# A change to a kernel

A Trainium2 kernel in raw Bass. Each change is traced through the code before it is run; then its result is given, and at the end why.

## The inputs

The reference program's inputs, by name, type and shape:

~~~text
x: float32 [8, 256, 512]
ctx_2048: float32 [8, 256, 512]
mask_BxS2_bk0: bool [8, 256]
L0_xattn_q_w: float32 [512, 512]
L0_xattn_q_b: float32 [512]
L0_xattn_k_w: float32 [512, 512]
L0_xattn_k_b: float32 [512]
L0_xattn_v_w: float32 [512, 512]
L0_xattn_v_b: float32 [512]
L0_xattn_k_img_w: float32 [512, 512]
L0_xattn_k_img_b: float32 [512]
L0_xattn_v_img_w: float32 [512, 512]
L0_xattn_v_img_b: float32 [512]
L0_xattn_o_w: float32 [512, 512]
L0_xattn_o_b: float32 [512]
L0_xattn_norm_q_w: float32 [512]
L0_xattn_norm_k_w: float32 [512]
L0_xattn_norm_k_img_w: float32 [512]
L0_ffn_gate_weight: float32 [64, 512]
L0_ffn_w_gate: float32 [64, 512, 192]
L0_ffn_w_up: float32 [64, 512, 192]
L0_ffn_w_down: float32 [64, 192, 512]
L1_ffn_gate_w: float32 [1408, 512]
L1_ffn_up_w: float32 [1408, 512]
L1_ffn_down_w: float32 [512, 1408]
L1_ffn_gate_s: float32 [1408]
L1_ffn_up_s: float32 [1408]
L1_ffn_down_s: float32 [512]
~~~

## The kernel

This version passes the check below. Parts that the changes do not touch are left out, as marked.

~~~python
from contextlib import ExitStack
import numpy as np
import concourse.bass as bass
from concourse import mybir
F32 = mybir.dt.float32
F32R = mybir.dt.float32r
F16 = mybir.dt.float16
I32 = mybir.dt.int32
U32 = mybir.dt.uint32
U8 = mybir.dt.uint8
ALU = mybir.AluOpType
ACT = mybir.ActivationFunctionType
AX = mybir.AxisListType
P = 128
B, S, D = 8, 256, 512
T = B * S
NT = T // P
TPB = S // P
DC = D // P
NH, HD = 16, 32
HG = P // HD
E, K, I = 64, 8, 192
NBLK = T * K // P + E
GB = 4
NTAB = NBLK + 2 * GB
IB = I - P
NWB = 3
WORDS, WORDS_AT = 3, (1, 9, 17, 25)
F, FC = 1408, 1408 // P
# ... lines 30 to 32 left out
class Steps:
    def __init__(self, nc, ctx, name, names, lag=4):
        self.sem, self.names, self.lag, self.at = ctx.enter_context(nc.semaphore(name)), names, lag, 0
# ... lines 36 to 39 left out
        self.at = (self.at + 1) % len(self.names)
        ins.then_inc(self.sem, 1)
    def value(self, unit, name):
# ... lines 43 to 48 stand in the diff
    def __init__(self, nc, ctx, name, eng=None):
        self.sem, self.n, self.eng = ctx.enter_context(nc.semaphore(name)), 0, eng
    def __call__(self, ins):
# ... lines 52 to 58 stand in the diff
    with ExitStack() as ctx:
        sb = lambda name, shape, dt=F32: ctx.enter_context(nc.sbuf_tensor(name, shape, dt))
        ps = lambda name, shape, dt=F32: ctx.enter_context(nc.psum_tensor(name, shape, dt))
        sem = lambda name: ctx.enter_context(nc.semaphore(name))
        with ExitStack() as arriving:
# ... lines 64 to 71 stand in the diff
        kms, qms, krs, qrs = sb("kms", [P, 2]), sb("qms", [P, 2]), sb("krs", [P, 1]), sb("qrs", [P, 1])
        eps, minus_half, mean_w = sb("rms_eps", [P, 1]), sb("p_minus_half", [P, 1]), sb("mean_w", [P, P])
        pk, pv, pkT, pqT = [ps(n, [P, D]) for n in ("pk", "pv", "pkT", "pqT")]
# ... lines 75 to 77 left out
        s_rows, s_o, s_id, s_mean_w, s_eps, s_apart = sem("p_rows"), sem("p_o"), sem("p_id"), sem("p_mean_w"), sem("p_eps"), sem("p_apart")
        s_high, s_low, s_mean, s_centred, s_qw = sem("p_w_high"), sem("p_w_low"), sem("p_mean"), sem("p_centred"), sem("p_qw")
        peK, peV, peQ = [Steps(nc, ctx, "p_pe" + n, [n]) for n in "kvq"]
        peKT, peQT = [Steps(nc, ctx, "p_pe" + n, [n]) for n in ("kT", "qT")]
        dveC, dveX, dveV = Steps(nc, ctx, "p_dveC", ["low"]), Steps(nc, ctx, "p_dveX", ["low"]), Steps(nc, ctx, "p_dveV", ["vb"])
        dveK, dveQ = Steps(nc, ctx, "p_dveK", ["kb", "kr"]), Steps(nc, ctx, "p_dveQ", ["qb", "qr", "qn"])
        dveS = Steps(nc, ctx, "p_dveS", ["stats", "mv"])
        actC, actX = Steps(nc, ctx, "p_actC", ["high"]), Steps(nc, ctx, "p_actX", ["high"])
        actK, actQ = Steps(nc, ctx, "p_actK", ["sq", "sd", "kn"]), Steps(nc, ctx, "p_actQ", ["sq", "sd"])
        actKT, actQT = Steps(nc, ctx, "p_actKT", ["kT"]), Steps(nc, ctx, "p_actQT", ["qT"])
        poolR = Steps(nc, ctx, "p_poolR", ["var", "rstd"])
        block = ctx.enter_context(nc.Block())
# ... lines 90 to 92 left out
        @block.sync
        def _(eng):
            def weights(w):
                for n in range(2):
                    half = slice(n * DC // 2, (n + 1) * DC // 2)
                    eng.dma_start(raw_w[:, w, half, :], wT_in[w][:, half, :]).then_inc(s_w[w][n], 16)
            def context(t):
                peV.wait(eng, t - CBUF, "v")
                eng.dma_start(raw_c[:, t % CBUF, :, :], ctxT_in[t, :, :, :]).then_inc(s_c[t % CBUF], 16)
            def tokens(n):
# ... lines 103 to 109 left out
                eng.dma_start(x_at(n, raw_x, raw_c), xT_in[t, :, :, :]).then_inc(s_xT[t // (NT - 1)], 16)
            def residual(n):
                eng.dma_start(X[:, 4 * n:4 * n + 4, :],
                              x_in.rearrange("(n t p) d -> n p t d", p=P, t=4)[n]).then_inc(s_x[n], 16)
# ... lines 114 to 116 left out
            three = scratch[:, 1:4, :]
            eng.dma_start(three, rows_in[0:3, :].unsqueeze(0).to_broadcast([P, 3, D])).then_inc(s_rows, 16)
            context(1)
            eng.dma_start(two[:, :, :], rows_in[3:5, :].unsqueeze(0).to_broadcast([P, 2, D])).then_inc(s_rows, 16)
            tokens(0)
            residual(0)
            eng.dma_start(o_row, rows_in[5:6, :].to_broadcast([P, D])).then_inc(s_o, 16)
# ... lines 124 to 131 left out
        @block.gpsimd
        def _(eng):
            poolR.start(eng)
            eng.memset(minus_half[:, :], -0.5).then_inc(s_eps, 1)
            eng.memset(eps[:, :], RMS_EPS).then_inc(s_eps, 1)
            eng.memset(mean_w[:, :], 1.0 / D).then_inc(s_mean_w, 1)
            eng.memset(ident[:, :], 0.0).then_inc(s_id, 1)
            eng.wait_ge(s_id, 1)
            eng.affine_select(out=ident[:, :], in_=ident[:, :], compare_op=ALU.not_equal, fill=1.0, base=0,
                              pattern=[[-1, P]], channel_multiplier=1).then_inc(s_id, 1)
            eng.wait_ge(s_eps, 2)
            eng.wait_ge(s_o, 16)
            for t in tiles:
                dveS.wait(eng, t, "mv")
                poolR.done(eng.tensor_scalar_add(rstd[:, t:t + 1], mv[:, t % 2, 1:2], LN_EPS), "var")
                poolR.wait(eng, t, "var")
                poolR.done(eng.tensor_tensor(rstd[:, t:t + 1], rstd[:, t:t + 1], minus_half[:, :], ALU.pow), "rstd")
                eng.tensor_tensor(X[:, t, :], X[:, t, :], o_row, ALU.add)
        @block.tensor
        def _(eng):
            for x in (peK, peV, peQ, peKT, peQT):
                x.start(eng)
            def products(psum, high, low, w, first, ready):
                for c in range(DC):
                    if first:
# ... lines 157 to 163 left out
            def k(t):
                actC.wait(eng, t, "high")
                actK.wait(eng, t - 1, "kn")
# ... lines 167 to 170 left out
            def q(t):
                actX.wait(eng, t, "high")
                dveQ.wait(eng, t - 2, "qn")
                peQ.done(products(pq[t % 2], x_at(t, xh, ch), x_at(t, xl, cl), 0, t == 0, lambda: dveX.wait(eng, t, "low")), "q")
            def turn_k(t):
# ... lines 176 to 188 stand in the diff
                for c in range(DC):
                    eng.wait_ge(s_w[0][c * 2 // DC], 16)
                    m = eng.matmul(pq[1][:, :], mean_w[:, :], raw_w[:, 0, c, :], start=c == 0, stop=c == DC - 1)
                m.then_inc(s_mean, 1)
                eng.wait_ge(s_id, 2)
            for s in range(NT - 1):
                k(s)
                v(s)
                if s == 0:
                    mean()
# ... lines 199 to 213 left out
        @block.scalar
        def _(eng):
# ... lines 216 to 240 left out
            def k_normed(t):
                deviation(actK, t, dveK, "kb", pk[:, :], kms)
                dveK.wait(eng, t, "kr")
                peKT.wait(eng, t - 1, "kT")
# ... lines 245 to 248 left out
                turned(actQT, t, peQT, "qT", qT, pqT, tile[t])
# ... lines 250 to 279 left out
        def _(eng):
# ... lines 281 to 310 left out
            def q_normed(t):
# ... lines 312 to 314 left out
                peQT.wait(eng, t - 1, "qT")
                dveQ.done(eng.scalar_tensor_tensor(qn, pq[t % 2][:, :], qrs[:, 0:1], w_row, ALU.mult, ALU.mult), "qn")
# ... lines 317 to 328 left out
            for s in range(NT - 1):
# ... lines 330 to 337 left out
                if s == 0:
                    eng.scalar_tensor_tensor(w_row, qn, -HD ** -0.5, w_row, ALU.mult, ALU.mult).then_inc(s_qw, 1)
# ... lines 340 to 363 left out
    return [s_qw, s_mean, s_centred, s_high, s_low, s_mean_w, s_eps, s_id, s_o, s_rows] + [x.sem for x in (peK, peV, peQ, peKT, peQT, dveC, dveX, dveV, dveK, dveQ, dveS, actC, actX, actK, actQ, actKT, actQT, poolR)]
def attend(nc, a, used_up, qT, kT, V, Wraw, Wo, ident, y_dram, ffn_gu, ffn_d):
    GH, PAIR, UNITS = range(HG), 2, B * DC
# ... lines 367 to 370 left out
    with ExitStack() as ctx:
        sb = lambda name, shape, dt=F32: ctx.enter_context(nc.sbuf_tensor(name, shape, dt))
        ps = lambda name, shape, dt=F32: ctx.enter_context(nc.psum_tensor(name, shape, dt))
# ... lines 374 to 385 left out
        zero, s_zero, s_rest = sb("zero", [P, D]), ctx.enter_context(nc.semaphore("a_zero")), ctx.enter_context(nc.semaphore("a_rest"))
        s_words = ctx.enter_context(nc.semaphore("a_words"))
        HIGHS, LOWS = range(8, 8 + DC), range(12, 12 + DC)
        s_wo, s_high = ctx.enter_context(nc.semaphore("a_wo")), ctx.enter_context(nc.semaphore("a_wo_high"))
        block = ctx.enter_context(nc.Block())
        @block.sync
        def _(eng):
            eng.dma_start(Wraw[:, :, :], a["attn_wT"][3]).then_inc(s_wo, 16)
# ... lines 394 to 402 left out
            eng.dma_start(ffn_d, a["ffn_dT"].rearrange("p f d -> p (f d)")).then_inc(s_words, 16)
# ... lines 404 to 411 left out
        def _(eng):
            for x in (peS, peT, peO):
                x.start(eng)
            def scores(s):
                u, x, b, g = place_of(s)
                actE.wait(eng, s - 2, "E")
                for h in range(TPB):
                    for i in range(PAIR):
                        rows = bass.ts(x * PAIR + i, HD)
# ... lines 421 to 450 left out
        def _(eng):
            for x in (dveM, dveR, dveT):
                x.start(eng)
            for s in slots:
                if s < SLOTS:
                    peS.wait(eng, s, "S")
                    actE.wait(eng, s - BUFS, "E")
                    dveM.done(eng.tensor_reduce(low[:, s % BUFS, :, :], pS[s % 2][:, :, :, :], axis=AX.X, op=ALU.min), "M")
                r = s - 1
                if 0 <= r < SLOTS:
                    actE.wait(eng, r, "E")
# ... lines 462 to 473 left out
        def _(eng):
            for x in (actE, actT, actO):
                x.start(eng)
            for s in slots:
# ... lines 478 to 492 left out
                if s in HIGHS:
                    eng.wait_ge(s_wo, 16)
                    eng.activation(Wo[0][:, s - HIGHS[0], :], Wraw[:, s - HIGHS[0], :], ACT.Copy).then_inc(s_high, 1)
                if s % PAIRS == 0 and 0 <= s // PAIRS - 3 < UNITS:
                    u = s // PAIRS - 3
                    peO.wait(eng, u, "O")
                    actO.done(eng.activation(qT[:, u % DC, bass.ts(u // DC, S)], pO[u % 2][:, :], ACT.Copy), "O")
        @block.gpsimd
        def _(eng):
            poolN.start(eng)
            eng.memset(zero[:, :], 0.0).then_inc(s_zero, 1)
            for s in range(SLOTS):
                dveR.wait(eng, s, "R")
                for i in range(PAIR):
                    w = prob[:, s % BUFS, i, :, :]
                    poolN.done(eng.tensor_tensor(w, w, inv[:, s % BUFS, i, :].unsqueeze(2).to_broadcast([P, TPB, S]), ALU.mult), f"N{i}")
                if s in LOWS:
                    c = s - LOWS[0]
                    eng.wait_ge(s_high, c + 1)
                    eng.tensor_tensor(Wo[1][:, c, :], Wraw[:, c, :], Wo[0][:, c, :].bitcast(F32), ALU.subtract)
def by_unit(eng, one, n, unroll, peel):
    assert (n - peel) % unroll == 0 and peel % unroll == 0
    with eng.Fori(0, (n - peel) // unroll) as i:
        for u in range(unroll):
# ... lines 517 to 523 stand in the diff
        sb = lambda name, shape, dt=F32: ctx.enter_context(nc.sbuf_tensor(name, shape, dt))
        ps = lambda name, shape, dt=F32: ctx.enter_context(nc.psum_tensor(name, shape, dt))
# ... lines 526 to 532 stand in the diff
        s_r, s_h, s_half, s_apart = sem("r_r"), [sem(f"r_h{i}") for i in range(HBUF)], sem("r_half"), sem("r_apart")
        peO, peH, peL = Steps(nc, ctx, "r_peO", ["o"]), Steps(nc, ctx, "r_peH", ["hT"]), Steps(nc, ctx, "r_peL", ["l"])
        dveO, dveX = Steps(nc, ctx, "r_dveO", ["oTl"]), Steps(nc, ctx, "r_dveX", ["x", "stats", "mv"])
        dveS = Steps(nc, ctx, "r_dveS", ["shift"])
        dveB = Steps(nc, ctx, "r_dveB", ["l", "top", "rest", "mask", "cum"])
        actO, actH, actT = Steps(nc, ctx, "r_actO", ["oTh"]), Steps(nc, ctx, "r_actH", ["h"]), Steps(nc, ctx, "r_actT", ["hT"])
        pool = Steps(nc, ctx, "r_pool", ["var", "rstd"])
        block = ctx.enter_context(nc.Block())
        @block.sync
        def _(eng):
            eng.dma_start(Wr[:, :, :], a["router_wT"]).then_inc(s_r, 16)
            for t in tiles:
                actH.wait(eng, t, "h")
                eng.dma_start(h_dram[bass.ts(t, P), :], h[:, t % HBUF, :]).then_inc(s_h[t % HBUF], 16)
            for s in s_h:
                eng.wait_ge(s, 16 * NT // HBUF)
        @block.gpsimd
# ... lines 550 to 559 left out
        @block.tensor
        def _(eng):
            for x in (peO, peH, peL):
                x.start(eng)
            def project_out(t):
                dveO.wait(eng, t, "oTl")
                dveX.wait(eng, t - 2, "x")
                for c in range(DC):
                    for n, (l, r) in enumerate(THREE):
                        m = eng.matmul(po[t % 2][:, :], oT[l][:, t % 2, c, :], Wo[r][:, c, :],
                                       start=c == 0 and n == 0, stop=c == DC - 1 and n == 2)
                peO.done(m, "o")
            def turn(t):
# ... lines 573 to 579 stand in the diff
                dveB.wait(eng, t - 2, "l")
                for c in range(DC):
                    m = eng.matmul(pl[t % 2][:, :], hT[:, t % 2, c, :], Wr[:, c, :], start=c == 0, stop=c == DC - 1)
# ... lines 583 to 592 left out
        @block.scalar
        def _(eng):
            for x in (actO, actH, actT):
                x.start(eng)
            def high(t):
                peO.wait(eng, t - 2, "o")
                actO.done(eng.activation(oT[0][:, t % 2, :, :], qT[:, :, bass.ts(t, P)], ACT.Copy), "oTh")
            def norm(t):
                dveS.wait(eng, t, "shift")
                peH.wait(eng, t - HBUF, "hT")
                if t >= HBUF:
                    eng.wait_ge(s_h[t % HBUF], t // HBUF * 16)
                actH.done(eng.activation(h[:, t % HBUF, :], X[:, t, :], ACT.Identity, bias=lnp[:, t % 2, 1:2], scale=lnp[:, t % 2, 0:1]), "h")
            def turned(t):
                peH.wait(eng, t, "hT")
# ... lines 608 to 674 left out
def place(nc, a, W, Wgu, ffn_gu, s_ffn, L, mask16, cum16, m8, slot8, w8, blk_tok, endb, blk_tab, tab_dram):
    ROUND = 1.5 * 2.0 ** 23
    with ExitStack() as ctx:
        sb = lambda name, shape, dt=F32: ctx.enter_context(nc.sbuf_tensor(name, shape, dt))
        ps = lambda name, shape, dt=F32: ctx.enter_context(nc.psum_tensor(name, shape, dt))
        sem = lambda name: ctx.enter_context(nc.semaphore(name))
        before, ones16 = sb("before", [P, P], F16), sb("ones16", [P, P], F16)
# ... lines 682 to 692 left out
        both, part = key, key[:, :, :].bitcast(I32)
# ... lines 694 to 702 left out
        block = ctx.enter_context(nc.Block())
        @block.gpsimd
        def _(eng):
# ... lines 706 to 723 left out
            eng.tensor_tensor(marked[:, :, :], mask16[:, :, :], order[:, :].unsqueeze(1).to_broadcast([P, NT, E]), ALU.mult).then_inc(s_mark, 1)
        @block.tensor
        def _(eng):
            peL.start(eng)
            eng.wait_ge(s_signs, 1)
            eng.matmul(pcnt[:, :], ones16[:, :], cum16[:, NT - 1, :], start=True, stop=True).then_inc(s_count, 1)
# ... lines 730 to 759 left out
        def _(eng):
            for n in range(NWB):
                W.load(eng, n, n, W.s_landing[n])
            eng.dma_start(Wgu[:, :, :, :].rearrange("p n c f -> p (n c f)").bitcast(F32), ffn_gu).then_inc(s_ffn, 16)
# ... lines 764 to 769 left out
            eng.dma_start(blk_tab[0:1, :], tab_dram.rearrange("(o b) v -> o (b v)", o=1)).then_inc(s_tab2, 16)
            eng.wait_ge(s_tab2, 48)
        @block.vector
        def _(eng):
# ... lines 774 to 776 left out
            eng.tensor_tensor(L[:, :, :], L[:, :, :], m8[:, :, 0:1].to_broadcast([P, NT, E]), ALU.subtract).then_inc(s_sub, 1)
# ... lines 778 to 861 left out
class ExpertWeights:
    def __init__(self, nc, ctx, both, a):
        sb = lambda name, shape, dt=F32: ctx.enter_context(nc.sbuf_tensor(name, shape, dt))
        sem = lambda name: both.enter_context(nc.semaphore(name))
# ... lines 866 to 872 left out
    def load(self, eng, n, buf, landing):
        eng.dma_start(self.raw_gu[:, bass.ds(buf * DC, DC), :], self.a["exp_gu"][n]).then_inc(landing, 16)
        eng.dma_start(self.raw_d[:, bass.ds(buf * 2, 2), :], self.a["exp_d"][n]).then_inc(landing, 16)
# ... lines 876 to 900 left out
def used_groups(eng, endb):
    end = eng.value_load(endb[0:1, E - 1:E], min_val=T * K // P, max_val=NBLK)
    return eng.snap((end + GB - 1) // GB, min_val=T * K // P // GB, max_val=NBLK // GB)
def each_group(eng, begin, groups, one):
# ... lines 905 to 908 left out
    with eng.Fori(0, (NBLK // GB - least) // four) as n:
        first = eng.snap(n * four + least, min_val=least, max_val=NBLK // GB - four)
        with eng.If(first < groups):
            with eng.Fori(0, four) as j:
                i = eng.snap(first + j, min_val=least, max_val=NBLK // GB - 1)
                with eng.If(i < groups):
                    one(i)
def norm_scales(nc, ctx, name, eng, link, mv, lnp, s_var, s_root):
    link(eng.tensor_scalar_add(mv[:, :, 1], mv[:, :, 1], LN_EPS))
    eng.sem_inc(s_var, 1)
# ... lines 919 to 936 stand in the diff
        px, pg, ph, py = [[ps(f"m_{n}{i}", [P, D]) for i in range(2)] for n in ("x", "g", "h", "y")]
        s_g, s_apart = [sem(f"m_g{u}") for u in range(GB)], sem("m_apart")
        s_y, s_clear = [sem(f"m_y{u}") for u in range(2)], sem("m_clear")
        held = spares[:, :, :].rearrange("p i (n d) -> p (i n) d", d=D)
        rounds = [range(WORDS * r, min(WORDS * (r + 1), FC)) for r in range(len(WORDS_AT))]
        s_words, dveD = [sem(f"m_words{r}") for r in range(len(rounds))], Steps(nc, ctx, "m_dveD", ["words"])
        peX, peG = Steps(nc, ctx, "m_peX", ["xT"]), Steps(nc, ctx, "m_peG", ["g"])
        peH, peY = Steps(nc, ctx, "m_peH", ["hT"]), Steps(nc, ctx, "m_peY", ["y"])
# ... lines 945 to 949 left out
        raw_rows = [W.raw_gu[:, :, :].rearrange("p c f -> p (c f)")[:, bass.ts(n, D)] for n in range(NWB * DC * 2 * I // D)] + [W.raw_d[:, n, :] for n in range(NWB * 2)]
# ... lines 951 to 954 left out
        def entry(eng, b):
            e = eng.value_load(blk_tab[0:1, bass.ds((b + 2) * 2, 1)], min_val=0, max_val=E - 1)
            return e, eng.snap(e % NWB, min_val=0, max_val=NWB - 1)
        def begun(eng, b, most=E - NWB):
            return eng.value_load(blk_tab[0:1, bass.ds((b + 2) * 2 + 1, 1)], min_val=0, max_val=most)
        def split_next(eng, e, first, part):
            with eng.If(e > 0):
                n = e + (NWB - 1)
                peY.wait(eng, first - 1, "y")
                part(eng, n, n % NWB)
        @block.sync
        def _(eng):
            def one(b, u):
                e = begun(eng, b)
                actY.wait(eng, b, "y")
                eng.dma_start(y_dram[bass.ts(b, P), :], y[:, u % 2, :]).then_inc(s_y[u % 2], 16)
# ... lines 971 to 989 left out
            for r, chunks in enumerate(rounds):
                if r > 0:
                    dveD.wait(eng, chunks[0] - 1, "words")
                for n, f in enumerate(chunks):
                    eng.dma_start(held[:, n, :], ffn_d[:, bass.ts(f, D)]).then_inc(s_words[r], 16)
# ... lines 995 to 1002 left out
            eng.sem_inc(s_over, 1)
        @block.gpsimd
        def _(eng):
# ... lines 1006 to 1008 left out
            def gather(i, u, half):
                if u == 0:
                    poolI.wait(eng, i, "idx")
                peX.wait(eng, (i - 1) * GB + u, "xT")
                apart(eng, s_apart)
                eng.indirect_dma_start(xg[:, u, :].bitcast(F32), None, h_dram, bass.IndirectOffsetOnAxis(ap=idx[half][:, u:u + 1], axis=0)).then_inc(s_g[u], 16)
# ... lines 1015 to 1031 left out
            with eng.Fori(0, (NBLK // GB - least) // four) as n:
                first = eng.snap(n * four + least, min_val=least, max_val=NBLK // GB - four)
# ... lines 1034 to 1039 left out
            eng.wait_ge(W.s_low_gu, E)
            eng.wait_ge(W.s_low_d, E)
            for k in early:
# ... lines 1043 to 1045 left out
                for i in firsts:
# ... lines 1047 to 1053 left out
                    eng.indirect_dma_start(raw_rows[n % len(raw_rows)], None, y_dram, bass.IndirectOffsetOnAxis(ap=slot8[:, i, k:k + 1], axis=0)).then_inc(s_early[n % AHEAD], 16)
# ... lines 1055 to 1057 left out
        def _(eng):
# ... lines 1059 to 1066 left out
            def needs(b, e):
                return [(sem, eng.snap(value)) for sem, value in ((W.s_low_gu, e + 1), (dveX.sem, dveX.value(b, "xTl")))]
            def gate_up(b, u, e, buf, needed):
# ... lines 1070 to 1072 left out
                for c in range(DC):
                    for n, (l, r) in enumerate(THREE):
                        m = eng.matmul(pg[u % 2][:, 0:2 * I], xT[l][:, u % 2, c, :], W.gu[r][:, buf * DC + c, :],
                                       start=c == 0 and n == 0, stop=c == DC - 1 and n == 2)
                peG.done(m, "g")
            def turn_hidden(b, u):
# ... lines 1079 to 1081 left out
                eng.transpose(ph[par][:, 0:P].bitcast(F32R), hid_r[:, par, 0:P], identr[:, :])
                peH.done(eng.transpose(ph[par][0:IB, P:2 * P].bitcast(F32R), hid_r[:, par, P:I], identr[:, :]), "hT")
            def down(b, u, e, buf):
                par = u % 2
                W.ready_d(eng, e)
                dveT.wait(eng, b, "hTl")
                actY.wait(eng, b - 2, "y")
                (high, low), at = W.d, buf * 2
                for n, (left, right) in enumerate(((hidTm[:, par, 0, :], high[:, at, :]), (hidTm[:, par, 0, :], low[:, at, :]),
                                                   (hidTm[:, par, 1, :], high[:, at + 1, :]), (hidTm[:, par, 1, :], low[:, at + 1, :]),
# ... lines 1092 to 1098 stand in the diff
            e, buf = entry(eng, 0)
            gate_up(0, 0, e, buf, needs(0, e))
            def one(i, u, before, following):
# ... lines 1102 to 1118 left out
            def taken():
                return [(eng.snap(e, min_val=0, max_val=E - 1), eng.snap(buf, min_val=0, max_val=NWB - 1)) for e, buf in kept]
            used = used_groups(eng, endb)
# ... lines 1122 to 1124 left out
        @block.vector
        def _(eng):
# ... lines 1127 to 1130 left out
            def turned(b, u):
                actX.wait(eng, b, "xTh")
                peG.wait(eng, b - 2, "g")
                dveX.done(eng.tensor_tensor(xT[1][:, u % 2, :, :], px[u % 2][:, :].rearrange("p (c n) -> p c n", c=DC),
                                            xT[0][:, u % 2, :, :].bitcast(F32), ALU.subtract), "xTl")
            def hidden(b, u):
                actS.wait(eng, b, "silu")
                peH.wait(eng, b - 2, "hT")
                dveH.done(eng.tensor_tensor(hid[:, u % 2, :], pg[u % 2][:, I:2 * I], act_g[:, u % 2, :], ALU.mult), "h")
            def lows(b, u):
# ... lines 1141 to 1143 left out
                dveT.done(eng.tensor_tensor(hidTl[:, par, :], ph[par][:, 0:P], hidTm[:, par, 0, :].bitcast(F32), ALU.subtract), "hTc")
                dveT.done(eng.tensor_tensor(hidTm[IB:P, par, 1, :], ph[par][0:IB, P:2 * P], hidTm[0:IB, par, 1, :].bitcast(F32), ALU.subtract), "hTl")
            all_bits = Wgu[:, :, :, :].rearrange("p n c f -> p (n c f)").bitcast(I32)
# ... lines 1147 to 1153 stand in the diff
            dveB.done(eng.memset(low_bits[:, :], 0), "bits")
            dveD.done(eng.memset(held[:, WORDS, :].bitcast(I32), 0), "words")
            eng.wait_ge(s_ffn, 16)
            turned(0, 0)
            turned(1, 1)
            W.low_gu(eng, 1, 1)
            hidden(0, 0)
            W.low_d(eng, 1, 1)
            def one(b, u, before, first):
                turned(b + 2, u + 2)
                if first and u == 0:
                    W.low_gu(eng, 2, 2)
                e = begun(eng, b - 1)
                split_next(eng, before, b - 2, W.low_d)
                split_next(eng, e, b - 1, W.low_gu)
                hidden(b + 1, u + 1)
                lows(b, u)
                if first and u == 0:
                    W.low_d(eng, 2, 2)
                return e
            def blocks(i, first):
# ... lines 1175 to 1212 left out
        def _(eng):
            for x in (actX, actS, actT, actY):
                x.start(eng)
            def turned(b, u):
                peX.wait(eng, b, "xT")
# ... lines 1218 to 1223 left out
            def highs(b, u):
                peH.wait(eng, b, "hT")
# ... lines 1226 to 1233 left out
            def one(i, u, before, first):
                b = i * GB + u
                turned(b + 2, u + 2)
                if first and u == 0:
                    W.high_gu(eng, 2, 2)
                    W.high_d(eng, 2, 2)
                e = begun(eng, b - 1)
                split_next(eng, before, b - 2, W.high_d)
                split_next(eng, e, b - 1, W.high_gu)
                silu(b + 1, u + 1)
                highs(b, u)
                if not (first and u == 0):
                    out(b - 1, (u - 1) % GB, None if first and u < 3 else i * 32 + (u + 1) // 2 * 16)
# ... lines 1247 to 1249 left out
            W.high_gu(eng, 1, 1)
            W.high_d(eng, 1, 1)
            silu(0, 0)
            used = used_groups(eng, endb)
            def group(i, first):
                before = begun(eng, i * GB - 2)
                for u in range(GB):
                    before = one(i, u, before, first)
            group(0, True)
            each_group(eng, 1, used, lambda i: group(i, False))
# ... lines 1260 to 1266 stand in the diff
    ADDS = {0: 2, 1: 3, 2: 2, 3: 1, 4: 1, 8: 1}
    GATHERS = {1: 1, 2: 2, 3: 1, 4: 1, 5: 1, 6: 1, 7: 1}
    GATHERS_2, GATHERS_3 = {0: 2, 1: 2, 2: 2, 3: 1}, {4: 1, 5: 1, 6: 1, 7: 1, 8: 1, 9: 1, 10: 2}
    with ExitStack() as held_here:
        sb = lambda name, shape, dt=F32: held_here.enter_context(nc.sbuf_tensor(name, shape, dt))
        ps = lambda name, shape, dt=F32: held_here.enter_context(nc.psum_tensor(name, shape, dt))
        sem = lambda name: ctx.enter_context(nc.semaphore(name))
        Wdn = sb("ffn_d", [P, FC, D], F32R)
        hT = [sb(f"hT_{h}", [P, FC, S], F32R) for h in ("high", "low")]
        G = sb("G", [P, TPB, K, D])
        memT, mem = sb("memT_sb", [P, DC, S]), sb("mem_sb", [P, TPB, D])
# ... lines 1278 to 1289 stand in the diff
        prT = sb("mpT", [P, TPB, TPB, P])
        gs, us, ds_ = sb("gate_s", [P, FC]), sb("up_s", [P, FC]), sb("down_s", [P, D])
        gl, hid, o = sb("gl", [P, 2, S]), sb("f_hid", [P, 2, S]), sb("f_o", [P, TPB, D])
        ones, minus_half = sb("f_ones", [P, 1]), sb("minus_half", [P, TPB])
        odd_f, odd, exact = o[:, 0, :], sb("odd", [P, 1]), sb("exact", [1, 1], I32)
        px, py = [[ps(f"f_{n}{i}", [P, D]) for i in range(2)] for n in ("x", "y")]
        pgu, psc = [ps(f"f_g{i}", [P, D]) for i in range(GUB)], ps("f_sc", [P, TPB, S])
# ... lines 1297 to 1318 left out
        def _(eng):
# ... lines 1320 to 1323 left out
            def load(b):
                eng.dma_start(mem[:, :, :], a["mem"][:, bass.ts(b, TPB), :]).then_inc(s_mem, 16)
            load_T(0)
            eng.dma_start(open8[:, :, :], a["mask"].unsqueeze(0).to_broadcast([P, B, S])).then_inc(s_m, 16)
            added.wait(eng, 0, f"k{K - 2}_{TPB - 1}")
# ... lines 1329 to 1333 left out
            added.wait(eng, 0, f"k{K - 1}_{TPB - 1}")
            apart(eng, s_apart)
            eng.dma_start(Wdn[:, :, :].rearrange("p f d -> p (f d)").bitcast(F32), ffn_d).then_inc(s_ffn, 16)
# ... lines 1337 to 1339 left out
            def one(b, more, more2, late=0):
# ... lines 1341 to 1344 left out
                for i in TI:
                    dveY.wait(eng, b, f"o{i}")
                    eng.dma_start(out[bass.ts(b * TPB + i, P), :], o[:, i, :]).then_inc(s_o[i], 16)
# ... lines 1348 to 1351 left out
        def _(eng):
# ... lines 1353 to 1355 left out
            def gather(b, which):
                for i, k in which:
# ... lines 1358 to 1361 left out
                    eng.indirect_dma_start(G[:, i, k, :], None, y_dram,
                                           bass.IndirectOffsetOnAxis(ap=slot8[:, t, k:k + 1], axis=0)).then_inc(s_g[i][k], 16)
# ... lines 1364 to 1376 left out
            eng.wait_ge(s_over, 1)
# ... lines 1378 to 1404 left out
        def _(eng):
# ... lines 1406 to 1417 left out
            def keep_clock(times):
                for n in range(times):
                    eng.matmul(py[1][:, 0:S], ident[:, :], Wgu[:, 0, 0, 0:S].bitcast(F32), start=True, stop=True)
# ... lines 1421 to 1428 left out
            def turn_probs(b):
                for i in TI:
                    actC.wait(eng, b, f"e{i}")
                    for kt in range(TPB):
                        m = eng.transpose(ppT[:, i, bass.ts(kt, P)].bitcast(F32R), pr_r[:, i, bass.ts(kt, P)], identr[:, :])
# ... lines 1434 to 1439 left out
                        m = eng.matmul(px[i][:, :], prT[:, i, kt, :], mem[:, kt, :], start=kt == 0, stop=kt == TPB - 1)
                    peC.done(m, f"r{i}")
# ... lines 1442 to 1448 stand in the diff
            eng.wait_ge(s_odd, 1)
            eng.matmul(py[0][0:1, 0:1], odd[:, :], ones[:, :], start=True, stop=True).then_inc(s_sum, 1)
# ... lines 1451 to 1458 left out
            def gate_up(b, more, way, late):
                beside = {1: lambda: turn(b + 1, "x3T", "n"), 2: lambda: scores(b + 1), 4: lambda: turn_probs(b + 1), 6: lambda: read(b + 1)}
                for f in fs:
# ... lines 1462 to 1467 left out
                    for n in range(2):
                        for c in range(DC):
                            for part, x in enumerate(x4T):
                                m = eng.matmul(pgu[f % GUB][:, bass.ts(n, S)], Wgu[:, n, c, bass.ts(f, P)].bitcast(way), x[:, c, :].bitcast(way),
                                               start=c == 0 and part == 0, stop=c == DC - 1 and part == 1)
                    peG.done(m, f"g{f}")
            def down(b, more, way):
                eng.wait_ge(s_ffn, 32)
# ... lines 1476 to 1504 left out
        @block.vector
        def _(eng):
            for x in (dveA, dveC, dveH, dveY):
# ... lines 1508 to 1514 stand in the diff
                if k > 0:
                    dveA.wait(eng, b, f"k{k - 1}_{i}")
                eng.wait_ge(s_g[i][k], b * 16)
                dveA.done(eng.scalar_tensor_tensor(X[:, t, :], G[:, i, k, :], w8[:, t, k:k + 1], X[:, t, :], ALU.mult, ALU.add), f"k{k}_{i}")
            def moments(b, step, tag, last, written, st, m):
                for i in TI:
# ... lines 1521 to 1523 left out
                    step.done(eng.bn_stats(st[:, i, :], X[:, b * TPB + i, :]), f"st{tag}{i}")
# ... lines 1525 to 1595 left out
            for i in TI:
                added.wait(eng, 0, f"k{K - 1}_{i}")
# ... lines 1598 to 1645 left out
        def _(eng):
            for x in (actC, actG, actH):
                x.start(eng)
            eng.wait_ge(s_over, 1)
# ... lines 1650 to 1688 left out
            def one(b, more, more2, late=0):
                beside = {0: turned_3, 1: exps, 3: turned_probs}
                for f in fs:
# ... lines 1692 to 1696 left out
                    actG.done(eng.activation(gl[:, f % 2, :], pgu[f % GUB][:, 0:S], ACT.Silu, scale=gs[:, f:f + 1]), f"g{f}")
# ... lines 1698 to 1710 left out
def build(nc, a, out):
    h_dram = nc.dram_tensor("h_rows", (T, D), F32).ap()
    y_dram = nc.dram_tensor("y_rows", (NBLK * P, D), F32).ap()
    tab_dram = nc.dram_tensor("block_table", (NTAB, 2), I32).ap()
# ... lines 1715 to 1724 stand in the diff
        low_bits = sb("low_bits", [P, D], I32)
# ... lines 1726 to 1735 stand in the diff
        s_over = ctx.enter_context(nc.semaphore("s_over"))
        with ExitStack() as moe:
# ... lines 1738 to 1745 stand in the diff
    tok = f["ctx_2048"].reshape(NT, P, DC, P)
    mem = f["ctx_2048"].reshape(B, S, DC, P)
    down = f["L0_ffn_w_down"]
    gu = np.concatenate([f["L0_ffn_w_gate"], f["L0_ffn_w_up"]], axis=2)
    return {
        "x": f["x"].reshape(T, D),
        "xT": np.ascontiguousarray(f["x"].reshape(NT, P, DC, P).transpose(0, 3, 2, 1)),
        "ctxT": np.ascontiguousarray(tok.transpose(0, 3, 2, 1)),
        "attn_wT": np.stack([chunks(f["L0_xattn_" + n + "_w"].T) for n in ("q", "k_img", "v_img", "o")]),
        "rows": np.stack([f["L0_xattn_" + n] for n in ("norm_k_img_w", "q_b", "k_img_b", "v_img_b", "norm_q_w", "o_b")]),
        "router_wT": chunks(f["L0_ffn_gate_weight"].T),
        "exp_gu": np.ascontiguousarray(gu.reshape(E, DC, P, 2 * I).transpose(0, 2, 1, 3)),
        "exp_d": np.stack([down[:, 0:P], np.concatenate([down[:, P:I]] * 2, axis=1)], axis=2),
# ... lines 1759 to 1778 left out
~~~

## The check

Each version is built for the chip and then run in the instruction-level simulator with its race detector on. The run must end, and the outputs must be finite and agree with the reference within bounds. A version can fail by a data race, a semaphore race, a deadlock, NaN or inf, wrong values, a read of memory that it has not written, or a refusal by the build. The simulator fills memory that was never written with NaN and refuses most reads of bytes that still belong to an earlier tile.

## Change 1, to the kernel above

~~~diff
--- before.py
+++ after.py
@@ -43,6 +43,10 @@
         return (unit + self.lag) * len(self.names) + self.names.index(name) + 1
     def wait(self, eng, unit, name):
         eng.wait_ge(self.sem, self.value(unit, name))
+def two_names(nc, ctx, name, shape):
+    with ExitStack() as first:
+        rows = first.enter_context(nc.sbuf_tensor(name, shape, F32))
+    return rows, ctx.enter_context(nc.sbuf_tensor(name + "_r", shape, F32R))
 def apart(eng, sem):
     eng.sem_inc(sem, 1)
 class Chain:
@@ -52,7 +56,7 @@
         self.n += 1
         ins.then_inc(self.sem, 1)
         self.eng.wait_ge(self.sem, self.n)
-def project(nc, x_in, xT_in, ctxT_in, wT_in, rows_in, X, qT, kT, V, ident, scratch, spare_row):
+def project(nc, x_in, xT_in, ctxT_in, wT_in, rows_in, X, qT, kT, V, ident, identr, scratch, scratch_r, spare_row):
     LAG, TURN = 2, 3
     tiles, CBUF = range(NT), 2
     ORDER = (1, 2, 0)
@@ -64,8 +68,9 @@
             raw_w, raw_c, raw_x = [arriving.enter_context(nc.sbuf_tensor(f"raw_{n}", [P, k, DC, w], F32)) for n, k, w in (("w", 3, D), ("c", CBUF, P), ("x", 1, P))]
         Wl, cl, xl = [sb(f"low_{n}", [P, k, DC, w], F32R) for n, k, w in (("w", 3, D), ("c", CBUF, P), ("x", 1, P))]
         Wh, ch, xh = [sb(f"high_{n}", [P, k, DC, w], F32R) for n, k, w in (("w", 3, D), ("c", CBUF, P), ("x", 1, P))]
-        scratch = scratch[:, :, :].rearrange("p i (n d) -> p (i n) d", d=D)
+        scratch, scratch_r = [x[:, :, :].rearrange("p i (n d) -> p (i n) d", d=D) for x in (scratch, scratch_r)]
         kn, qn, q_row, k_row = [scratch[:, i, :] for i in range(4)]
+        kn_r, qn_r = [scratch_r[:, i, :] for i in range(2)]
         two = sb("two_rows", [P, 2, D])
         v_row, w_row, o_row = two[:, 0, :], two[:, 1, :], spare_row
         stats, mv, rstd = sb("ln1_stats", [P, 2, 6]), sb("ln1_mv", [P, 2, 2]), sb("ln1_scale", [P, NT])
@@ -176,13 +181,13 @@
                 actK.wait(eng, t, "kn")
                 actKT.wait(eng, t - 1, "kT")
                 for c in range(DC):
-                    m = eng.transpose(pkT[:, bass.ts(c, P)], kn[:, bass.ts(c, P)], ident[:, :])
+                    m = eng.transpose(pkT[:, bass.ts(c, P)].bitcast(F32R), kn_r[:, bass.ts(c, P)], identr[:, :])
                 peKT.done(m, "kT")
             def turn_q(t):
                 dveQ.wait(eng, t, "qn")
                 actQT.wait(eng, t - 1, "qT")
                 for c in range(DC):
-                    m = eng.transpose(pqT[:, bass.ts(c, P)], qn[:, bass.ts(c, P)], ident[:, :])
+                    m = eng.transpose(pqT[:, bass.ts(c, P)].bitcast(F32R), qn_r[:, bass.ts(c, P)], identr[:, :])
                 peQT.done(m, "qT")
             def mean():
                 eng.wait_ge(s_mean_w, 1)
@@ -517,7 +522,7 @@
             one(i * unroll + u, u, lambda k: True)
     for t in range(n - peel, n):
         one(t, t % unroll, lambda k, t=t: t + k < n)
-def route(nc, a, h_dram, X, qT, Wo, L, mask16, cum16, m8, ident):
+def route(nc, a, h_dram, X, qT, Wo, L, mask16, cum16, m8, identr):
     tiles, HBUF = range(NT), 4
     THREE = ((0, 0), (0, 1), (1, 0))
     with ExitStack() as ctx:
@@ -526,7 +531,7 @@
         sem = lambda name: ctx.enter_context(nc.semaphore(name))
         Wr = sb("router_w", [P, DC, E])
         oT = [sb(f"oT_{h}", [P, 2, DC, P], F32R) for h in ("high", "low")]
-        h, hT = sb("h", [P, HBUF, D]), sb("hT", [P, 2, DC, P])
+        (h, h_r), hT = two_names(nc, ctx, "h", [P, HBUF, D]), sb("hT", [P, 2, DC, P])
         stats, mv, lnp = sb("ln2_stats", [P, 2, 6]), sb("ln2_mv", [P, 2, 2]), sb("ln2_scale_shift", [P, 2, 2])
         minus_half, rest = sb("r_minus_half", [P, 1]), sb("rest", [P, E])
         po, ph, pl = [ps(f"po{i}", [P, D]) for i in range(2)], [ps(f"ph{i}", [P, D]) for i in range(2)], [ps(f"pl{i}", [P, E]) for i in range(2)]
@@ -573,7 +578,7 @@
                 actH.wait(eng, t, "h")
                 actT.wait(eng, t - 2, "hT")
                 for c in range(DC):
-                    m = eng.transpose(ph[t % 2][:, bass.ts(c, P)], h[:, t % HBUF, bass.ts(c, P)], ident[:, :])
+                    m = eng.transpose(ph[t % 2][:, bass.ts(c, P)].bitcast(F32R), h_r[:, t % HBUF, bass.ts(c, P)], identr[:, :])
                 peH.done(m, "hT")
             def choose(t):
                 actT.wait(eng, t, "hT")
@@ -919,18 +924,13 @@
     eng.wait_ge(s_root, 1)
     link(eng.reciprocal(lnp[:, :, 0], lnp[:, :, 0]))
     link(eng.scalar_tensor_tensor(lnp[:, :, 1], mv[:, :, 0], -1.0, lnp[:, :, 0], ALU.mult, ALU.mult))
-def experts(nc, block, ctx, h_dram, y_dram, W, Wgu, ffn_d, X, slot8, w8, spares, low_bits, s_ffn, s_over, blk_tok, endb, blk_tab, ident):
+def experts(nc, block, ctx, h_dram, y_dram, W, Wgu, ffn_d, X, slot8, w8, spares, low_bits, s_ffn, s_over, blk_tok, endb, blk_tab, identr):
     with ExitStack() as held_here:
         sb = lambda name, shape, dt=F32: held_here.enter_context(nc.sbuf_tensor(name, shape, dt))
         ps = lambda name, shape, dt=F32: held_here.enter_context(nc.psum_tensor(name, shape, dt))
         sem = lambda name: ctx.enter_context(nc.semaphore(name))
         idx = [sb(f"idx{n}", [P, GB], U32) for n in range(2)]
-        def two_names(name, shape):
-            with ExitStack() as first:
-                rows = first.enter_context(nc.sbuf_tensor(name, shape, F32))
-            return rows, sb(name + "_r", shape, F32R)
-        hid, hid_r = two_names("hid", [P, 2, I])
-        identr, s_identr = sb("identr", [P, P], F32R), sem("m_identr")
+        hid, hid_r = two_names(nc, held_here, "hid", [P, 2, I])
         hidTl = sb("hidTl", [P, 2, P], F32R)
         xg, xT = sb("xg", [P, GB, D], F32R), [sb(f"bxT{h}", [P, 2, DC, P], F32R) for h in "hl"]
         act_g, hidTm, y = sb("act_g", [P, 2, I]), sb("hidTm", [P, 2, 2, P], F32R), sb("y", [P, 2, D])
@@ -1092,7 +1092,6 @@
                                                    (hidTl[:, par, :], high[:, at, :]))):
                     m = eng.matmul(py[par][:, :], left, right, start=n == 0, stop=n == 4)
                 peY.done(m, "y")
-            eng.wait_ge(s_identr, 1)
             eng.wait_ge(s_clear, 1)
             turn(0, 0, 1)
             turn(1, 1, 1)
@@ -1147,7 +1146,6 @@
             for i in range(2):
                 last = eng.memset(ph[i][IB:P, P:2 * P], 0.0)
             last.then_inc(s_clear, 1)
-            eng.tensor_copy(identr[:, :], ident[:, :]).then_inc(s_identr, 1)
             poolI.wait(eng, 1, "idx")
             W.low_gu(eng, 0, 0)
             W.low_d(eng, 0, 0)
@@ -1260,7 +1258,7 @@
             last = eng.snap(used * GB - 1, min_val=T * K // P - 1, max_val=NBLK - 1)
             out(last, GB - 1, eng.snap(used * 32, min_val=T * K // P * 8, max_val=NBLK * 8))
         return dveE
-def finish(nc, block, ctx, a, out, y_dram, X, spares, spare, slot8, w8, Wgu, ffn_d, low_bits, s_ffn, s_over, added, ident):
+def finish(nc, block, ctx, a, out, y_dram, X, spares, spare, slot8, w8, Wgu, ffn_d, low_bits, s_ffn, s_over, added, ident, identr):
     TI, fs, GUB = range(TPB), range(FC), 3
     downs = [(i, f) for i in TI for f in fs]
     TURN_AT = FC + 5
@@ -1278,12 +1276,7 @@
         open8, neg, valid = sb("mask_b", [P, B, S], U8), sb("neg", [P, S]), sb("valid", [P, B])
         stats, mv, lnp = sb("n_stats", [P, TPB, 6]), sb("n_mv", [P, TPB, 2]), sb("n_lnp", [P, TPB, 2])
         stats4, mv4, lnp4 = sb("n_stats4", [P, TPB, 6]), sb("n_mv4", [P, TPB, 2]), sb("n_lnp4", [P, TPB, 2])
-        def two_names(name, shape):
-            with ExitStack() as first:
-                rows = first.enter_context(nc.sbuf_tensor(name, shape, F32))
-            return rows, sb(name + "_r", shape, F32R)
-        (xn, xn_r), (pr, pr_r) = two_names("xn", [P, TPB, D]), two_names("mp", [P, TPB, S])
-        identr, s_identr = sb("f_identr", [P, P], F32R), sem("f_identr")
+        (xn, xn_r), (pr, pr_r) = [two_names(nc, held_here, n, [P, TPB, w]) for n, w in (("xn", D), ("mp", S))]
         x3T = spare[1].rearrange("p (i c n) -> p i c n", i=TPB, c=DC)
         x4T = [sb(f"x4T_{h}", [P, DC, S], F32R) for h in ("high", "low")]
         score, nmax, tot, inv = sb("score", [P, TPB, S]), sb("nmax", [P, TPB, 2]), sb("mtot", [P, TPB]), sb("minv", [P, TPB])
@@ -1442,7 +1435,6 @@
             eng.wait_ge(s_over, 1)
             added.wait(eng, 0, f"k{K - 1}_0")
             keep_clock(6)
-            eng.wait_ge(s_identr, 1)
             turn(0, "x3T", "n")
             scores(0)
             keep_clock(3)
@@ -1508,7 +1500,6 @@
                 x.start(eng)
             link = Chain(nc, ctx, "f_link", eng)
             eng.wait_ge(s_over, 1)
-            eng.tensor_copy(identr[:, :], ident[:, :]).then_inc(s_identr, 1)
             link(eng.memset(ones[:, :], 1.0))
             def add_expert(b, i, k):
                 t = b * TPB + i
@@ -1715,10 +1706,10 @@
     ffn_gu, ffn_d = nc.dram_tensor("ffn_gu_words", (P, 2 * DC * F), F32).ap(), nc.dram_tensor("ffn_d_words", (P, FC * D), F32).ap()
     with ExitStack() as ctx:
         sb = lambda name, shape, dt=F32, ctx=ctx: ctx.enter_context(nc.sbuf_tensor(name, shape, dt))
-        X, ident = sb("X", [P, NT, D]), sb("ident", [P, P])
+        X, (ident, identr) = sb("X", [P, NT, D]), two_names(nc, ctx, "ident", [P, P])
         slot8, w8 = sb("slot8", [P, NT, K], U32), sb("w8", [P, NT, K])
         blk_tok, endb, blk_tab = sb("blk_tok", [P, NTAB], U32), sb("endb", [P, E], I32), sb("blk_tab", [1, 2 * NTAB], I32)
-        spares = sb("spares", [P, 2, NT * E])
+        spares, spares_r = two_names(nc, ctx, "spares", [P, 2, NT * E])
         spare = [spares[:, i, :] for i in range(2)]
         L = spare[0].rearrange("p (t e) -> p t e", t=NT)
         mask16, cum16 = [spare[1].bitcast(F16).rearrange("p (n t e) -> p n t e", n=2, t=NT)[:, n, :, :] for n in range(2)]
@@ -1726,10 +1717,10 @@
         m8 = low_bits[:, 0:NT * K].bitcast(F32).rearrange("p (t k) -> p t k", t=NT)
         with ExitStack() as first:
             qT, kT, V = sb("qT", [P, DC, T], ctx=first), sb("kT", [P, DC, T], ctx=first), sb("V", [P, NT, D], ctx=first)
-            used_up = project(nc, a["x"], a["xT"], a["ctxT"], a["attn_wT"], a["rows"], X, qT, kT, V, ident, spares, low_bits[:, :].bitcast(F32))
+            used_up = project(nc, a["x"], a["xT"], a["ctxT"], a["attn_wT"], a["rows"], X, qT, kT, V, ident, identr, spares, spares_r, low_bits[:, :].bitcast(F32))
             Wraw, Wo = sb("wo_raw", [P, DC, D], ctx=first), [sb(f"wo_{h}", [P, DC, D], F32R, ctx=first) for h in ("high", "low")]
             attend(nc, a, used_up, qT, kT, V, Wraw, Wo, ident, y_dram, ffn_gu, ffn_d)
-            route(nc, a, h_dram, X, qT, Wo, L, mask16, cum16, m8, ident)
+            route(nc, a, h_dram, X, qT, Wo, L, mask16, cum16, m8, identr)
         Wgu = sb("ffn_gu", [P, 2, DC, F], F32R)
         s_ffn = ctx.enter_context(nc.semaphore("s_ffn"))
         both = ctx.enter_context(ExitStack())
@@ -1738,8 +1729,8 @@
             W = ExpertWeights(nc, moe, both, a)
             place(nc, a, W, Wgu, ffn_gu, s_ffn, L, mask16, cum16, m8, slot8, w8, blk_tok, endb, blk_tab, tab_dram)
             block = both.enter_context(nc.Block())
-            added = experts(nc, block, both, h_dram, y_dram, W, Wgu, ffn_d, X, slot8, w8, spares, low_bits, s_ffn, s_over, blk_tok, endb, blk_tab, ident)
-        finish(nc, block, both, a, out, y_dram, X, spares, spare, slot8, w8, Wgu, ffn_d, low_bits, s_ffn, s_over, added, ident)
+            added = experts(nc, block, both, h_dram, y_dram, W, Wgu, ffn_d, X, slot8, w8, spares, low_bits, s_ffn, s_over, blk_tok, endb, blk_tab, identr)
+        finish(nc, block, both, a, out, y_dram, X, spares, spare, slot8, w8, Wgu, ffn_d, low_bits, s_ffn, s_over, added, ident, identr)
 def lay_out(i):
     f = {k: np.ascontiguousarray(v) for k, v in i.items()}
     chunks = lambda wT: np.ascontiguousarray(wT.reshape(-1, P, wT.shape[-1]).transpose(1, 0, 2))
~~~

### Trace

1. The hunks in order:
 - A module-level `two_names(nc, ctx, name, shape)` is added.
 - `project` takes `identr` and `scratch_r`.
 - `scratch_r` is rearranged like `scratch`, giving `kn_r, qn_r`.
 - `turn_k` and `turn_q` transpose `kn_r`/`qn_r` by `identr` into `pkT`/`pqT` viewed as F32R.
 - `route` takes `identr` in place of `ident`, allocates `h, h_r` together, and `turn` transposes `h_r` into `ph` as F32R.
 - `experts` takes `identr`. Its own `identr`, `s_identr`, the PE wait and the DVE copy go.
 - `finish` takes both, and the same four things go there.
 - `build` makes `ident, identr` and `spares, spares_r` by `two_names` and passes them on.

2. Does `two_names` give two handles over the same bytes? `first.enter_context(nc.sbuf_tensor(name, shape, F32))` is left before `ctx.enter_context(nc.sbuf_tensor(name + "_r", shape, F32R))`, with nothing allocated between. Both dtypes have 4 bytes and the shape is equal. The removed local helpers had the same two statements, and `hid`/`hid_r`, `xn`/`xn_r` and `mp`/`mp_r` rested on that placement in a version that gave right values. The F32 handle stays in use after its release while the `_r` handle keeps the range reserved in `ctx`. In `build` the owner is the outer `ctx`, so `ident` and `spares` live to the end. In `route` it is the function's own `ctx`, alive throughout its block. Later tensors cannot land on them.

3. Evaluation order on the combined lines. `X, (ident, identr) = sb("X", ...), two_names(...)` allocates X, then the pair: 128 × 4 = 512 bytes, as `ident` took alone. `spares_r` is 2 × 1024 × 4 = 8192 bytes, as before. `h_r` is 4 × 512 × 4 = 8192 bytes, as `h` was. No level grows; `experts` and `finish` each lose 512 bytes. Space is no concern. The new names `ident_r`, `spares_r` and `h_r` repeat no printed tensor name.

4. Row indices in `project`. NT·E = 1024, so `"p i (n d) -> p (i n) d"` with d = 512 gives four rows. `kn` is row 0 and `qn` row 1; `kn_r, qn_r` take `range(2)` of the same arrangement. Rows match byte for byte. Row 1 first holds a broadcast weight from the DMA into `scratch[:, 1:4, :]`, which the s = 0 fold reads as `qn`. Could PE read that instead of a normalized q? `turn_q(0)` begins with `dveQ.wait(eng, t, "qn")`, and `qn` is written by the `scalar_tensor_tensor` that carries that step. The write of trip t first waits `peQT.wait(eng, t - 1, "qT")`, so trip 1 waits for transpose 0, and trip 15 for 14. The k side has `actK.wait(eng, t, "kn")` before the read and `peKT.wait(eng, t - 1, "kT")` before the rewrite. The new handles read the very bytes those waits order.

5. Who writes `identr` before the first transpose? Pool does, under the name `ident`: memset raises `s_id` to 1, Pool waits for it, and `affine_select` raises it to 2. PE has `eng.wait_ge(s_id, 2)` at the end of `mean()`, called at s == 0 after `v(0)`. The calls to `turn_k` in the main loop stand in lines left out, but the old transposes needed the same wait for `ident` at the same places, and the diff does not move them. The values 0.0 and 1.0 have the same bits through either name.

6. Are the new operands legal? `eng.transpose(pkT[...].bitcast(F32R), kn_r[...], identr[:, :])` has an F32R input, F32R identity and PSUM output viewed as F32R, all 4-byte. The PSUM page of the Trainium skill says transposes write the input dtype uncast, so matching views are proper. The form equals `eng.transpose(ph[par][:, 0:P].bitcast(F32R), hid_r[...], identr[:, :])`. Each output is 128 × 128, four to one 2 KiB bank; they do not accumulate, so a cleared bit between them loses no sum. Start partitions are 0 and addresses are multiples of 4.

7. Is there a builder check on who produces F32R data? `identr` was formerly written by a DVE copy into an F32R tensor; now only an F32 handle writes it. The same holds in the passing code for `hid_r`, written by `dveH.done(eng.tensor_tensor(hid[...]...))` and read by PE as F32R. Now both operands have that origin, in the same operand family of the same instruction. Nothing printed distinguishes the identity in this respect; a small residue of doubt stays.

8. Does F32R transposition lose bits? This matters most in `route`, where `hT` is an F32 tensor feeding the expert choice. In `experts`, `lows` forms `ph - hidTm.high` after an F32R transpose of `hid_r`, and `turned` forms `px - xT[0]`. Those lows carry information only if the transpose keeps the full word. The added instructions therefore move the values unchanged, as the skill's "uncast" states.

9. `route` ordering. `turn(t)` has `actH.wait(eng, t, "h")` before reading slot t % 4. ACT's rewrite has `peH.wait(eng, t - HBUF, "hT")` and, from t = 4, `s_h[t % HBUF] >= t // HBUF * 16`. At t = 4 that is slot 0, 16; at t = 9, slot 1, 32; at t = 15, slot 3, 48. The readers are still covered through `h_r`. `identr` was written two blocks earlier, and `project`'s PE wait already followed it.

10. Removed waits in `experts`. PE loses `s_identr >= 1` but keeps `s_clear >= 1`, raised by the DVE memset immediately before the removed copy. Nothing else was ordered by the copy. On DVE the neighbours are now a PSUM memset and `poolI.wait`; neither touches what the other reads. The increment and wait go together, so no wait hangs. The `ident` parameter is gone; the printed lines leave no other use there, and the rest is left out.

11. Removed waits in `finish`. PE still has `s_over >= 1` and `added.wait(eng, 0, f"k{K - 1}_0")`. The copy was the first DVE work after `s_over`. Did its wait also cover reuse of PSUM by `turn(0, "x3T", "n")`? The turn needs the normalized rows, whose producers follow DVE's adds `added.wait(eng, 0, f"k{K - 1}_{i}")`. The turn's own wait is left out, but its input `xn` cannot exist earlier. `keep_clock` preceded the removed wait and is unchanged. `ident` remains a parameter for it.

12. Does the 512-byte shift create a new overlap between late `experts` work and early `finish` writes? `memT`, `mem`, `mask_b`, `G` and `Wdn` are allocated ahead of the old `f_identr`, so they keep their addresses. Later `finish` buffers move down by 512, and so do the `experts` buffers after `hid`, keeping their relation. `xn`/`mp` stay, while `hidTl` and `xg` slide under `mp`: these are block-loop buffers, and `mp` is written after a normalization that follows the adds. No new unordered pair appears.

13. Weighing: every new handle covers bytes whose writer and reader are already joined by semaphores, both removed semaphores lose wait and increment together, and space shrinks. The riskiest new access is the first PE read of `identr` in `project`, written by Pool under another name; `eng.wait_ge(s_id, 2)` closes it. The remaining doubt is a builder objection to aliased F32R operands or an unseen use of a dropped name. The forecast is a pass.

Verdict before the run: it passes the check (chance of passing: 87 in 100).

### Result

The version read memory that it had not written, or went out of bounds.

~~~text
RuntimeError: Attempt to read data for sbuf tensor ident_r (id: 8) accessed memory that's potentially conflicting with
  - ident (line 48, 
~~~

## Trying a fix

The message, cut after `ident (line 48,`, names the read tensor `ident_r`, id 8, and its conflict `ident`; line 48 is likely `rows = ...` in `two_names`. Pool's `memset` and `affine_select` fill the bytes as `ident`, and PE reads them as `ident_r`. The diff's `X, (ident, identr)` line caused this: the kernel before copied `ident` into a separate `identr`. Steps 2 and 7 trusted the `hid_r` precedent, but that handle is a transpose's data operand, never its identity. Why one alias passes and the other does not is not shown. The repair needs one F32R tensor, written as itself and viewed as F32. Building it in `mean_w` before that takes 1/D costs no bytes. `kn_r`, `qn_r` and `h_r`, data operands like `hid_r`, stay.

~~~diff
--- before.py
+++ after.py
@@ -140,9 +140,12 @@
             eng.memset(minus_half[:, :], -0.5).then_inc(s_eps, 1)
             eng.memset(eps[:, :], RMS_EPS).then_inc(s_eps, 1)
+            eng.memset(mean_w[:, :], 0.0).then_inc(s_id, 1)
+            eng.wait_ge(s_id, 1)
+            eng.affine_select(out=mean_w[:, :], in_=mean_w[:, :], compare_op=ALU.not_equal, fill=1.0, base=0,
+                              pattern=[[-1, P]], channel_multiplier=1).then_inc(s_id, 1)
+            eng.wait_ge(s_id, 2)
+            eng.tensor_copy(identr[:, :], mean_w[:, :]).then_inc(s_id, 1)
+            eng.wait_ge(s_id, 3)
             eng.memset(mean_w[:, :], 1.0 / D).then_inc(s_mean_w, 1)
-            eng.memset(ident[:, :], 0.0).then_inc(s_id, 1)
-            eng.wait_ge(s_id, 1)
-            eng.affine_select(out=ident[:, :], in_=ident[:, :], compare_op=ALU.not_equal, fill=1.0, base=0,
-                              pattern=[[-1, P]], channel_multiplier=1).then_inc(s_id, 1)
             eng.wait_ge(s_eps, 2)
             eng.wait_ge(s_o, 16)
@@ -196,5 +199,5 @@
                     m = eng.matmul(pq[1][:, :], mean_w[:, :], raw_w[:, 0, c, :], start=c == 0, stop=c == DC - 1)
                 m.then_inc(s_mean, 1)
-                eng.wait_ge(s_id, 2)
+                eng.wait_ge(s_id, 3)
             for s in range(NT - 1):
                 k(s)
@@ -1707,5 +1710,6 @@
     with ExitStack() as ctx:
         sb = lambda name, shape, dt=F32, ctx=ctx: ctx.enter_context(nc.sbuf_tensor(name, shape, dt))
-        X, (ident, identr) = sb("X", [P, NT, D]), two_names(nc, ctx, "ident", [P, P])
+        X, identr = sb("X", [P, NT, D]), sb("identr", [P, P], F32R)
+        ident = identr[:, :].bitcast(F32)
         slot8, w8 = sb("slot8", [P, NT, K], U32), sb("w8", [P, NT, K])
         blk_tok, endb, blk_tab = sb("blk_tok", [P, NTAB], U32), sb("endb", [P, E], I32), sb("blk_tab", [1, 2 * NTAB], I32)
~~~

The identity now has one owner, written by a copy with F32R output, and 0 and 1 survive rounding. Every Pool step on `mean_w` waits for the one before, PE waits for `s_id` at 3, and `s_mean_w` rises only after the value 1/D is written. No space is added. The main risk is a second refusal that the first one hid: `kn_r`, `qn_r` or `h_r` may meet the same check, since their bytes are written under their F32 names. Chance of passing: 56 in 100.

The patched version passed the check.

The run confirms that one F32R tensor, written under its own name and viewed as F32, cures the refusal; `kn_r`, `qn_r` and `h_r` met none. It does not show why those aliases pass, and the patched version was not run on a chip. The change is kept but for the two names of the identity: it is one tensor again, and a single Pool copy writes it, where `experts` and `finish` each made a copy before. The price is order: `mean_w` takes 1/D only after the identity is copied. "The kernel before copied" holds for `experts` and `finish`; `project` and `route` used `ident` itself.

## Why change 1 failed

The deciding rule is the stated check: a read is refused of bytes that still belong to an earlier tile. The message is cut and does not show which read of `ident_r` was refused. Before the change no transpose read the identity under a second name: `project` and `route` transposed by `ident` itself, and `experts` and `finish` by a tensor that VectorE had written under the name PE read.

That is not the whole rule, since `spares_r`, `h_r` and `hid_r` stay shared in the patched version. By the code only the checker objects: same bytes, 4-byte dtypes, write before read through `s_id`, though the calls of `turn_k` and `turn_q` stand in lines left out. By this reading the patch only quiets the check: the transposes use the same values as before, and no fault that a chip would meet is removed. Neither version was run on a chip.

The trace in hindsight. Step 5 is true as far as it goes but stopped short. It asked who writes `identr` and answered "Pool does, under the name `ident`", then closed with "The values 0.0 and 1.0 have the same bits through either name". That settles the values, not a checker that tracks which tensor owns the bytes. Step 13 is wrong that `eng.wait_ge(s_id, 2)` closes the risk: it orders the first read but does not change which name the checker holds. The doubt that step 13 kept was of the builder, while the refusal came on a read in the simulator.

Step 7 came closest, but claimed "Nothing printed distinguishes the identity". Three things do: its place in the transpose; its writer, which is Pool before its loop, against VectorE for `hid` and `qn` and ScalarE for `h`; and its life, since it is written once in `project` and also read in later functions, while `qn`, `h` and `hid` are each written and transposed within one function. No run separates them. In the patched version Pool still writes the identity, now under the name that PE reads. Step 2 carried the success of `hid`, `xn` and `mp` over to `ident` without testing these differences. Steps 10 and 11 weighed the removed copies as ordering alone, though step 7 had noted that the copy wrote an F32R tensor, which is the name that PE read.

In step 12, "`hidTl` and `xg` slide under `mp`" was asserted without sums: `finish` allocates after the `moe` stack closes, and part of what was allocated in it stands in lines left out. It did not affect the result.

To carry over. When a change reads bytes under a second name, check which name makes the last write before each read; another aliased pair that passes does not clear one that is written or used differently.
